# A change to a kernel

A Trainium2 kernel in raw Bass. Each change is traced through the code before it is run; then its result is given, and at the end why.

## The inputs

From the reference program:

~~~python
kernel_name = 'mk_xattn_ffn_d1_seqx_r4_da0f9e'
~~~

The reference program's inputs, by name, type and shape:

~~~text
x: float32 [2, 1024, 256]
ctx_1024: float32 [2, 77, 256]
mask_BxSxS2_ik0: int32 [2, 1024, 77]
L0_xattn_Wq: float32 [256, 256]
L0_xattn_bq: float32 [256]
L0_xattn_Wk: float32 [256, 256]
L0_xattn_bk: float32 [256]
L0_xattn_Wv: float32 [256, 256]
L0_xattn_bv: float32 [256]
L0_xattn_Wo: float32 [256, 256]
L0_xattn_bo: float32 [256]
L0_ffn_ln1_g: float32 [256]
L0_ffn_ln1_b: float32 [256]
L0_ffn_attn_w: float32 [256, 256]
L0_ffn_ln2_g: float32 [256]
L0_ffn_ln2_b: float32 [256]
L0_ffn_gate_w: float32 [8, 256]
L0_ffn_gate_proj: float32 [8, 1024, 256]
L0_ffn_up_proj: float32 [8, 1024, 256]
L0_ffn_down_proj: float32 [8, 256, 1024]
~~~

## The kernel

This version passes the check below. Parts that the changes do not touch are left out, as marked.

~~~python
from contextlib import ExitStack
import concourse.bass as bass
from concourse import mybir
F32 = mybir.dt.float32
F32R = mybir.dt.float32r
BF16 = mybir.dt.bfloat16
I32 = mybir.dt.int32
U32 = mybir.dt.uint32
ALU = mybir.AluOpType
ACT = mybir.ActivationFunctionType
AX_X = mybir.AxisListType.X
P = 128
BATCH, SEQ, D, KEYS = 2, 1024, 256, 77
HEADS, HD = 16, 16
KD = D // P
TOKENS = BATCH * SEQ
TILES = TOKENS // P
# ... lines 18 to 29 left out
EXPERTS, INTER, TOPK = 8, 1024, 2
IC = INTER // P
FULL_BLOCKS = TOKENS * TOPK // P
SOON, SOON_TILES, FIRST_BLOCKS = 4, 9, 6
BLOCKS = FULL_BLOCKS + EXPERTS - 1 + FIRST_BLOCKS
USUAL_BLOCKS = FULL_BLOCKS + EXPERTS // 2
SPARE = BLOCKS - FULL_BLOCKS
COUNTS = TILES + SOON
LIST_ROWS = EXPERTS * TOKENS + SPARE * P
LIST_COLS = LIST_ROWS // P
WCOLS = KD * 2 * INTER + IC * D
GU_COLS = KD * 2 * INTER
DN_COLS = WCOLS - GU_COLS
SPLIT = 2 * WCOLS
GATHERS = 4
LOADS = 4
SLOTS = 3
# ... lines 47 to 54 stand in the diff
def chunk_heads(c):
    width = min(P, SCORES - c * P)
    first = c * P // KEYS
    return first, (c * P + width - 1) // KEYS - first + 1
def head_columns():
    import numpy as np
# ... lines 61 to 71 left out
class Step(tuple):
    def __new__(cls, n, r, unroll):
        step = super().__new__(cls, (n, r))
        step.unroll = unroll
        return step
# ... lines 77 to 82 left out
def number(step):
    return step.unroll * step[0] + step[1]
LN1, XT, QK, PV, PROJ, LN2, MIX, LIST, SCATTER = range(9)
LAST = TILES - 1
DRAIN = LAST + PROJ - MIX
def number_is(tile, n):
    return isinstance(number(tile), int) and number(tile) == n
def in_drain(tile):
    return isinstance(number(tile), int) and number(tile) >= DRAIN
def within(tile, count):
    t = number(tile)
    return not isinstance(t, int) or 0 <= t < count
def wait_count(eng, sem, count):
    if not isinstance(count, int) or count > 0:
        eng.wait_ge(sem, count)
def wait_apart(eng, sem, count, met):
    eng.wait_ge(sem, count)
    eng.sem_inc(met, 1)
def pipeline(eng, body, count, lag, first, unroll=2, begin=0, spare=0):
    rounds = (count - first - spare) // unroll
    for i in range(begin, first):
        body(Step(i // unroll, i % unroll, unroll))
    with eng.Fori(first // unroll, first // unroll + rounds) as n:
        for r in range(unroll):
            body(Step(n, r, unroll))
    for i in range(first + unroll * rounds, count + lag):
        body(Step(i // unroll, i % unroll, unroll))
def xattn_moe(nc, x, ctx, mask, wqT, wkT, wvT, woT, awT, gwT, columns, bv, bo, slot_rows, experts, out):
    with ExitStack() as stack:
# ... lines 112 to 115 left out
        z2_rows = nc.dram_tensor("z2_rows", (TOKENS + P, D), F32).ap()
        out_rows = out.rearrange("b s d -> (b s) d")
        v_rows = nc.dram_tensor("v_rows", (SCORES, BATCH * VW), F32).ap()
        lists = nc.dram_tensor("lists", (LIST_ROWS, 2), I32).ap()
        psum = stack.enter_context(nc.psum_tensor("psum", [P, 8, 512], F32))
# ... lines 121 to 127 stand in the diff
            return qx_bank[:, D:D + EXPERTS] if in_drain(tile) else mix_bank[:, D:D + EXPERTS]
        def ranks_ps(tile):
            return small[0] if in_drain(tile) else o_bank[:, HEADS * VW:HEADS * VW + EXPERTS]
        ident = sb("ident", [P, P])
        below = sb("below", [P, P], BF16)
        ones = sb("ones", [P, P], BF16)
# ... lines 134 to 140 left out
        bv_sb = sb("bv", [P, D])
        bo_sb = sb("bo", [P, D])
# ... lines 143 to 152 left out
        rows = sb("rows", [P, GATHERS, D])
# ... lines 154 to 157 left out
        o_sb = sb("o_sb", [P, 2, D])
# ... lines 159 to 167 left out
        before = sb("before", [P, 2, EXPERTS], BF16)
# ... lines 169 to 177 left out
        zeros = sb("zeros", [P, D])
        J = BLOCKS + 1
# ... lines 180 to 182 left out
        cnt = sb("cnt", [1, EXPERTS])
        least = sb("least", [1, EXPERTS])
        over = sb("over", [1, COUNTS])
        missing = sb("missing", [1, EXPERTS])
# ... lines 187 to 212 left out
        blk = sb("blk", [P, BLOCKS, 2], I32)
        zg = rows
        gather_at = sb("gather_at", [P, GATHERS, 1], I32)
        add_at = sb("add_at", [P, 2, 1], I32)
# ... lines 217 to 220 left out
        so_far = sb("so_far", [P, 2, D])
# ... lines 222 to 229 left out
        x1_sb = tile_sb("x1_sb", [P, TILES, D])
        x_sb = tile_sb("x_sb", [P, TILES, D])
# ... lines 232 to 242 left out
        ctx_sb = tile_sb("ctx_sb", [P, BATCH, D])
        ctxT = tile_sb("ctxT", [P, KD, BATCH, KEYS])
        wq_sb, wk_sb, wv_sb, wo_sb, aw_sb = (tile_sb(n, [P, KD, D]) for n in ("wq", "wk", "wv", "wo", "aw"))
        xf, z, h = (tile_sb(n, [P, 2, D]) for n in ("xf", "z", "h"))
# ... lines 247 to 281 left out
        top_done, topi_done, topf_done, hot_done, chosen_done, before_done, tok_done, e2_done, rank_ps = (
            sem(n) for n in ("top_done", "topi_done", "topf_done", "hot_done", "chosen_done",
                             "before_done", "tok_done", "e2_done", "rank_ps"))
# ... lines 285 to 288 left out
        cnt_ps, tab, row_done, tab_done, due_done = (
            sem(n) for n in ("cnt_ps", "tab", "row_done", "tab_done", "due_done"))
        blk_in = [sem(f"blk_in{i}") for i in range(GATHERS)]
        zg_in = [sem(f"zg_in{i}") for i in range(GATHERS)]
        tb_ps, tb_done, tbh_done, tbl_done, g_ps, u_ps, silu_done, act_done, aT_ps, aTh_done, aTl_done, y_ps, y_done, added = (
            sem(n) for n in ("tb_ps", "tb_done", "tbh_done", "tbl_done", "g_ps", "u_ps", "silu_done", "act_done",
                             "aT_ps", "aTh_done", "aTl_done", "y_ps", "y_done", "added"))
        split_met, hop_step = sem("split_met"), sem("hop_step")
        dve_met, pool_met = sem("dve_met"), sem("pool_met")
        at_done, add_at_done, out_done = sem("at_done"), sem("add_at_done"), sem("out_done")
# ... lines 299 to 301 left out
        z2_tiles = z2_rows[0:TOKENS, :].rearrange("(b n p) d -> n b p d", b=2, p=P)
# ... lines 303 to 305 left out
        def late(tile):
            return isinstance(number(tile), int) and number(tile) >= SOON_TILES
# ... lines 308 to 310 left out
            return pair[:, number(tile) - SOON_TILES + 2, :, :] if late(tile) else pair[:, tile.par, :, :]
        early = [Step(0, n, GATHERS) for n in range(GATHERS)]
        def rows_T_bank(block_):
            return bank[6][:, D:2 * D] if number_is(block_, 1) else bank[6][:, 0:D]
        def weights(buffer, slot, width, at, cols):
            return buffer[:, bass.ds(slot * width + at, cols)]
# ... lines 317 to 326 stand in the diff
            return weights(split_w, slot, SPLIT, part * CHUNK, CHUNK)
        def low(slot, part):
            return weights(split_w, slot, SPLIT, WCOLS + part * CHUNK, CHUNK)
        def due_parts(eng, it, split):
            n = number(it)
            for back_, parts in ((1, LATE), (0, EARLY)):
                if isinstance(n, int) and not FIRST_BLOCKS - 1 <= n - back_ < BLOCKS:
                    continue
                with eng.If(eng.value_load(due_tab[0:1, bass.ds(n - back_, 1)], min_val=0, max_val=1)):
                    expert = eng.value_load(due_expert_tab[0:1, bass.ds(n - back_, 1)], min_val=1, max_val=EXPERTS - 1)
                    slot = eng.value_load(due_slot_tab[0:1, bass.ds(n - back_, 1)], min_val=0, max_val=SLOTS - 1)
                    split(slot, expert, parts)
# ... lines 339 to 342 left out
        def _(sp):
# ... lines 344 to 366 left out
            sp.dma_start(z2_rows[TOKENS:TOKENS + P, :], zeros[:, :]).then_inc(pad_out, 16)
            sp.wait_ge(v_in, 32)
            sp.dma_start(low_cols(0, 0, WCOLS), experts[0]).then_inc(w_in, 16)
            def store(t):
# ... lines 371 to 376 left out
                soon = not isinstance(number(t), int) or number(t) < SOON_TILES
# ... lines 378 to 380 left out
            def soon_lists():
                for par in range(2):
                    sp.wait_ge(listed[par], 16 * TOPK * ((SOON_TILES + 1 - par) // 2))
                for n in range(SOON):
                    sp.dma_start(blk[:, n], lists[n * P:(n + 1) * P, :]).then_inc(soon_in, 16)
# ... lines 386 to 388 left out
            pipeline(sp, store, SOON_TILES, TILES - SOON_TILES, 0)
            sp.wait_ge(w_in, 16)
            sp.sem_inc(raw_ready, 1)
            sp.wait_ge(acc_soon, 16 * SOON_TILES)
            sp.wait_ge(acc_out, 16 * (TILES - SOON_TILES))
            for e in range(1, EXPERTS):
                if e == SLOTS:
                    sp.wait_ge(due_done, 1)
                if e >= SLOTS:
                    sp.wait_ge(y_ps, sp.value_load(done_tab[0:1, e - SLOTS:e - SLOTS + 1], min_val=1, max_val=BLOCKS))
                    sp.sem_inc(split_met, 1)
# ... lines 400 to 403 left out
                sp.sem_inc(raw_ready, 1)
            every = sp.value_load(added_tab[0:1, 0:1], min_val=16 * USUAL_BLOCKS, max_val=16 * BLOCKS)
            sp.wait_ge(added, every)
            sp.sem_inc(out_done, 1)
        @block.gpsimd
        def _(pool):
# ... lines 410 to 418 left out
            nc.gpsimd.memset(missing[:, :], 0.0).then_inc(hop_step, 1)
# ... lines 420 to 425 left out
            nc.gpsimd.memset(ones[:, :], 1.0).then_inc(consts, 1)
            nc.gpsimd.memset(half_neg[:, :], -0.5).then_inc(consts, 1)
            nc.gpsimd.memset(v_heads[:, :, :, HD:VW], 1.0).then_inc(consts, 1)
            nc.gpsimd.memset(before[:, 0, :], 0.0).then_inc(consts, 1)
# ... lines 430 to 447 left out
            def root_x(g):
                group = slice(GROUP * g, GROUP * (g + 1))
                pool.wait_ge(var[0], GROUP * (g + 1))
                nc.gpsimd.tensor_scalar(var_eps_x[:, group], mv_x[:, group, 1], EPS, None, ALU.add).then_inc(eps[0], 1)
                pool.wait_ge(eps[0], g + 1)
                nc.gpsimd.tensor_tensor(rstd_x[:, group], var_eps_x[:, group], half_neg[:, :], ALU.pow).then_inc(rs[0], 1)
            def root(norm, t, used=None, used_count=0):
                par = t[1]
                wait_apart(pool, var[norm], number(t) + 1, pool_met)
                nc.gpsimd.tensor_scalar(var_eps[norm][:, par, 0:1], mv[norm][:, par, 1:2], EPS, None, ALU.add).then_inc(eps[norm], 1)
                width, steps_ = 1, 1
                if norm == 1:
                    width, steps_ = 2, 2
                    nc.gpsimd.tensor_scalar(var_eps[norm][:, par, 1:2], mv[norm][:, par, 1:2], 1.0 + EPS, EPS * EPS, ALU.mult, ALU.add).then_inc(eps[norm], 1)
# ... lines 462 to 465 left out
            def tiles(it):
                t0, t4, t5, t6, t7, t8 = (back(it, lag) for lag in (LN1, PROJ, LN2, MIX, LIST, SCATTER))
                if within(t6, TILES):
                    pool.wait_ge(h_done, number(t6) + 1)
                    nc.gpsimd.tensor_tensor(of(x_sb, t6), of(x1_sb, t6), h[:, t6[1], :], ALU.add).then_inc(acc_done, 1)
# ... lines 471 to 474 left out
                if within(t7, TILES):
# ... lines 476 to 478 left out
                    if number_is(t7, LAST):
                        pool.wait_ge(before_done, LAST)
                    nc.gpsimd.tensor_tensor(before[:, 1 - par, :], before[:, par, :], chosen[:, par, :], ALU.add).then_inc(before_done, 1)
                    if not late(t7):
                        wait_count(pool, listed[par], 16 * TOPK * t7[0])
                        pool.sem_inc(pool_met, 1)
                    nc.gpsimd.tensor_copy(pair_of(t7)[:, :, 0], of(tokens, t7)).then_inc(tok_done, 1)
                if number_is(t8, SOON_TILES):
                    pool.wait_ge(soon_in, 16 * SOON)
                if within(t8, TILES):
                    wait_apart(pool, pair_done, number(t8) + 1, pool_met)
                    for k in range(TOPK):
                        nc.gpsimd.indirect_dma_start(
                            lists, bass.IndirectOffsetOnAxis(ap=pos_of(t8)[:, k:k + 1], axis=0),
                            pair_of(t8)[:, k, :], None, bounds_check=LIST_ROWS - 1).then_inc(listed[t8[1]], 16)
# ... lines 494 to 497 left out
                if number_is(it, PV):
                    root_x(1)
                    root_x(2)
                if number_is(it, PV + 1):
# ... lines 502 to 514 left out
            def load_list(n, row):
                nc.gpsimd.dma_start(blk[:, n], lists[bass.ds(row, P), :]).then_inc(blk_in[n % GATHERS], 16)
            def soon_rows():
# ... lines 518 to 521 left out
                pool.sem_inc(pool_met, 1)
                for n in range(SOON):
                    nc.gpsimd.tensor_copy(gather_at[:, n, :], blk[:, n, 0:1]).then_inc(at_done, 1)
                for n in range(2):
                    gather_rows(n, n)
            def soon_sums():
# ... lines 528 to 530 left out
                for n in range(2):
                    nc.gpsimd.tensor_copy(add_at[:, n, :], blk[:, n, 0:1]).then_inc(add_at_done, 1)
                for n in range(2):
                    wait_apart(pool, add_at_done, n + 1, pool_met)
                    gather_sums(n)
            def gather_rows(n, place_):
                wait_apart(pool, at_done, n + 1, pool_met)
                nc.gpsimd.indirect_dma_start(
                    zg[:, place_, :], None, z2_rows,
                    bass.IndirectOffsetOnAxis(ap=gather_at[:, place_, :], axis=0),
                    bounds_check=TOKENS + P - 1).then_inc(zg_in[place_], 16)
            def gather_sums(par):
                nc.gpsimd.indirect_dma_start(
                    so_far[:, par, :], None, out_rows,
                    bass.IndirectOffsetOnAxis(ap=add_at[:, par, :], axis=0),
                    bounds_check=TOKENS - 1, oob_is_err=False).then_inc(read[par], 16)
            pipeline(pool, tiles, TILES, SCATTER, SCATTER)
# ... lines 548 to 551 left out
            def serve(it, only=None):
                has = member(only)
                b, s, c = back(it, 0), back(it, GATHERS + 1), back(it, GATHERS + 2)
                a = b if only is not None else back(it, -1)
                if has(a):
                    row = entry(pool, row_tab, a, 0, LIST_ROWS - P)
                    nc.gpsimd.dma_start(blk[:, number(a)], lists[bass.ds(row, P), :]).then_inc(blk_in[a[1]], 16)
                if has(b):
                    pool.wait_ge(blk_in[b[1]], 16 * b[0])
                    wait_count(pool, tb_ps, number(b) - GATHERS + 1)
# ... lines 562 to 588 stand in the diff
            act_e.dma_start(vecs[:, :, :], columns).then_inc(vecs_in, 16)
            act_e.dma_start(mask_raw[:, 0:GROUP, :].bitcast(I32), mask[:, 0:GROUP, :]).then_inc(mask_in[0], 16)
            act_e.dma_start(bo_sb[:, :], bo.partition_broadcast(P)).then_inc(bo_in, 16)
            act_e.dma_start(bv_sb[:, :], bv.partition_broadcast(P)).then_inc(bv_in, 16)
            act_e.dma_start(mask_raw[:, GROUP:TILES, :].bitcast(I32), mask[:, GROUP:TILES, :]).then_inc(mask_in[1], 16)
            act_e.dma_start(slots[:, :, :], slot_rows).then_inc(slots_in, 16)
# ... lines 595 to 597 left out
            def tiles(it):
                t0, t1, t2, t3, t4, t5, t6, t7 = (back(it, lag) for lag in (LN1, XT, QK, PV, PROJ, LN2, MIX, LIST))
                def weights_out(r):
# ... lines 601 to 603 left out
                    nc.scalar.activation(pT[:, t3[1], c0:c0 + n, :], bank[r][:, 0:n * P], ACT.Copy).then_inc(pT_done, 1)
                def exponentials(part):
                    c0, c1 = part * PART_HEADS * KEYS, (part + 1) * PART_HEADS * KEYS
                    act_e.wait_ge(s_done, 2 * number(t2) + part + 1)
# ... lines 608 to 618 left out
                if within(t1, TILES):
                    act_e.wait_ge(xnT_ps, number(t1) + 1)
                    nc.scalar.activation(xnT[:, t1[1], :, :], qx_bank[:, 0:D], ACT.Copy).then_inc(xnT_done, 1)
# ... lines 622 to 643 left out
                if isinstance(number(it), int):
                    for part in FIRST_HIGH.get(number(it), ()):
                        act_e.wait_ge(w_in, 16)
                        nc.scalar.activation(high(0, part), low(0, part).bitcast(F32), ACT.Copy).then_inc(hi_done, 1)
                if number_is(t3, LAST):
                    rows_T(early[0])
                    rows_T(early[1])
                if number_is(t4, LAST):
                    second_weight(back(it, MIX))
                    gated(0, early[0])
                    gated(1, early[0])
                if number_is(t5, LAST):
                    gated(0, early[1])
                    acts_T(early[0])
                    gated(1, early[1])
                if number_is(t6, LAST):
                    rows_T(early[2])
# ... lines 661 to 663 left out
                if within(t0, TILES):
                    if isinstance(number(t0), int):
# ... lines 666 to 669 left out
            def split(slot, expert, parts):
                act_e.wait_ge(raw_ready, expert + 1)
                act_e.sem_inc(split_met, 1)
                for part in parts:
                    nc.scalar.activation(high(slot, part), low(slot, part).bitcast(F32), ACT.Copy).then_inc(hi_done, 1)
# ... lines 675 to 680 left out
            def gated(half, b):
                act_e.wait_ge(g_ps, 2 * number(b) + half + 1)
                wait_count(act_e, act_done, 2 * number(b) - 1 + half)
                nc.scalar.activation(silu[:, half, :], bank[2 * half], ACT.Silu).then_inc(silu_done, 1)
            def acts_T(c):
                for half in range(2):
                    act_e.wait_ge(aT_ps, 2 * number(c) + half + 1)
                    wait_count(act_e, y_ps, number(c))
                    nc.scalar.activation(aT_hi[:, 4 * half:4 * half + 4, :], bank[4 + half], ACT.Copy).then_inc(aTh_done, 1)
            def experts_(it, only=None):
                a, b, c = back(it, 0), back(it, 1), back(it, 2)
                has = member(only)
                if has(b):
                    gated(0, b)
                if has(c):
                    acts_T(c)
                if has(b):
                    gated(1, b)
                if has(a):
# ... lines 700 to 702 left out
                if has(c):
                    due_parts(act_e, it, split)
            pipeline(act_e, tiles, TILES, LIST, SCATTER)
            pipeline(act_e, experts_, USUAL_BLOCKS, 2, 2 * GATHERS, GATHERS, 3)
            blocks_behind(act_e, experts_, 2)
        @block.vector
        def _(dve):
            dve.wait_ge(iota_done, 6)
            nc.vector.tensor_scalar(fill[:, :, 0], fill[:, :, 0], P - 1, TOKENS, ALU.bitwise_and, ALU.bitwise_or).then_inc(fill_done, 1)
            dve.wait_ge(ctxT_ps, 1)
            nc.vector.tensor_copy(ctxT[:, :, :, :], bank[0][:, 0:KD * BATCH * KEYS]).then_inc(ctxT_done, 1)
            def split(slot, expert, parts):
                for part in parts:
                    dve.wait_ge(hi_done, PARTS * expert + part + 1)
                    nc.vector.tensor_tensor(low(slot, part), low(slot, part).bitcast(F32), high(slot, part).bitcast(F32),
                                            ALU.subtract).then_inc(w_ready, 1)
# ... lines 719 to 727 left out
            def tiles(it):
                t2, t4, t5, t6, t7 = (back(it, lag) for lag in (QK, PROJ, LN2, MIX, LIST))
# ... lines 730 to 737 left out
                def bank_pair(part):
                    g0, g1 = part * PART_BANKS, (part + 1) * PART_BANKS
                    return psum[:, g0:g1, 0:BANK_SCORES].rearrange("p g (s k) -> p g s k", s=BANK_HEADS)
                def maxima(part):
                    h0, h1 = part * PART_HEADS, (part + 1) * PART_HEADS
                    nc.vector.reduce_max(s_max[:, t2[1], h0:h1].rearrange("p (g s) -> p g s", g=PART_BANKS), bank_pair(part), AX_X).then_inc(max_done, 1)
                def below_maxima(part):
                    h0, h1 = part * PART_HEADS, (part + 1) * PART_HEADS
                    dve.wait_ge(max_done, 2 * number(t2) + part + 1)
                    nc.vector.tensor_tensor(
                        s_sb[:, t2[1], h0 * KEYS:h1 * KEYS].rearrange("p (g s k) -> p g s k", g=PART_BANKS, s=BANK_HEADS), bank_pair(part),
# ... lines 749 to 757 left out
                if number_is(t5, LAST):
                    gated(0, early[0])
                    gated(1, early[0])
                if within(t4, TILES):
                    dve.wait_ge(orec_done, number(t4) + 1)
                    nc.vector.tensor_tensor(o_sb[:, t4[1], :].rearrange("p (h d) -> p h d", h=HEADS), o3[:, :, 0:HD],
                                            o_rec[:, t4[1], :].unsqueeze(2).to_broadcast([P, HEADS, HD]), ALU.mult).then_inc(o_done, 1)
# ... lines 765 to 770 stand in the diff
                    wait_apart(dve, s_ps, number(t2) + 1, dve_met)
                    maxima(0)
                    wait_count(dve, p_done, 2 * number(t2) - 2)
                    below_maxima(0)
                    maxima(1)
                    below_maxima(1)
                if number_is(it, QK):
                    values()
                if number_is(it, PV + 1):
                    shift_of(1)
                    shift_of(2)
                if number_is(it, PV + 2):
                    shift_of(3)
                if within(t4, TILES):
                    if isinstance(number(t4), int) and number(t4) == 0:
# ... lines 786 to 789 left out
                    nc.vector.tensor_tensor(of(x1_sb, t4), proj_bank, of(x1_sb, t4), ALU.add).then_inc(x1_done, 1)
                    wait_apart(dve, x1_done, number(t4) + 1, dve_met)
                    norm_stats(1, of(x1_sb, t4), t4)
                if within(t7, TILES):
                    dve.wait_ge(rank_ps, n)
                    nc.vector.tensor_tensor(place[:, par, :], ranks_ps(t7), list_base[:, :], ALU.add).then_inc(place_done, 1)
                if number_is(t7, SOON_TILES):
                    dve.wait_ge(place_done, n)
                    dve.wait_ge(hop_step, 4 + EXPERTS + 5)
                    nc.vector.tensor_scalar(missing[:, 0:1], place[0:1, par, 0:1], -1.0, float(SOON * P), ALU.mult, ALU.add).then_inc(missing_step, 1)
                    dve.wait_ge(missing_step, 1)
                    nc.vector.tensor_scalar(missing[:, 0:1], missing[:, 0:1], 0.0, None, ALU.max).then_inc(missing_step, 1)
                if within(t4, TILES):
                    norm_moments(1, t4)
                if within(t5, TILES):
                    dve.wait_ge(aw_ps, number(t5) + 1)
                    wait_count(dve, acc_done, number(t5) - 1)
                    nc.vector.tensor_tensor(h[:, t5[1], :], h_bank, xf[:, t5[1], :], ALU.add).then_inc(h_done, 1)
# ... lines 808 to 823 left out
                if within(t7, TILES):
                    dve.wait_ge(picked_done, n)
                    with nc.allow_low_precision(reason="one of eight is not 0: a whole number under 2^24"):
                        nc.vector.tensor_reduce(pos_of(t7), picked[:, par, :, :], AX_X, ALU.add)
                if number_is(t7, LAST):
                    other_weight(back(it, LIST + 1), TILES)
# ... lines 830 to 838 stand in the diff
                    pick, m = t6[1], number(t6) + 1
                    wait_apart(dve, lg_ps, m, dve_met)
                    nc.vector.max(top[:, pick, :], logits_ps(t6)).then_inc(top_done, 1)
                    wait_apart(dve, top_done, m, dve_met)
                    nc.vector.max_index(top_i[:, pick, :], top[:, pick, :], logits_ps(t6)).then_inc(topi_done, 1)
# ... lines 844 to 849 left out
                    nc.vector.tensor_tensor(chosen[:, pick, :], hot[:, pick, 0, :], hot[:, pick, 1, :], ALU.add).then_inc(chosen_done, 1)
                if within(t5, TILES):
                    wait_count(dve, z2_out[t5[1]], 16 * t5[0])
                    norm_apply(3, z2[:, t5[1], :], h[:, t5[1], :], t5, 0, z2_done)
                if number_is(t5, LAST):
                    acts_T(early[0])
                    gated(0, early[1])
                    gated(1, early[1])
# ... lines 858 to 871 stand in the diff
                    nc.vector.bn_stats(stats_x[:, t, :], x_sb[:, t, :]).then_inc(st[0], 1)
                for t in range(GROUP * g, GROUP * (g + 1)):
                    dve.wait_ge(st[0], t + 1)
                    nc.vector.bn_aggr(mv_x[:, t, :], stats_x[:, t, :]).then_inc(var[0], 1)
            def shift_of(g):
# ... lines 877 to 879 left out
            def chunk_values():
                dve.wait_ge(v_in, 32)
                dve.wait_ge(slots_in, 16)
                for c0, c1, rows_ in ((0, CHUNKS - 1, P), (CHUNKS - 1, CHUNKS, SCORES - (CHUNKS - 1) * P)):
                    shape = [rows_, c1 - c0, CHUNK_SLOTS, VW]
                    for b in range(BATCH):
                        nc.vector.tensor_tensor(v_chunks[0:rows_, c0:c1, b, :, :],
                                                v_flat[0:rows_, c0:c1, b, :].unsqueeze(2).to_broadcast(shape),
                                                slots[0:rows_, c0:c1, :].unsqueeze(3).to_broadcast(shape), ALU.mult).then_inc(v_split, 1)
            def values():
                dve.wait_ge(bv_in, 16)
                dve.wait_ge(v_ps, 1)
                for b in range(BATCH):
                    nc.vector.tensor_tensor(v_heads[0:KEYS, :, b, 0:HD],
                                            v_bank[b][0:KEYS, 0:D].rearrange("p (h d) -> p h d", h=HEADS),
                                            bv_sb[0:KEYS, :].rearrange("p (h d) -> p h d", h=HEADS), ALU.add).then_inc(v_done, 1)
            def add_bias(i):
                dve.wait_ge(x_in[i], 16)
                dve.wait_ge(bo_in, 16)
                nc.vector.tensor_tensor(x1_sb[:, GROUP * i:GROUP * (i + 1), :], x_sb[:, GROUP * i:GROUP * (i + 1), :],
                                        bo_sb[:, :].unsqueeze(1).to_broadcast([P, GROUP, D]), ALU.add).then_inc(xb_done, 1)
            def constants():
# ... lines 902 to 907 left out
                nc.vector.tensor_scalar(list_base[:, :], expert_f[:, :], float(TOKENS), None, ALU.mult).then_inc(router_const, 1)
# ... lines 909 to 916 left out
            for m in range(KD):
                for q in range(PAIR):
                    nc.vector.tensor_scalar(k_pair[:, :, m, q, :],
                                            bank[1][:, m * BATCH * KEYS:(m + 1) * BATCH * KEYS].rearrange("p (b k) -> p b k", b=BATCH),
                                            vecs[:, bk_c, m:m + 1], head_of[:, q:q + 1], ALU.add, ALU.mult).then_inc(k_done, 1)
# ... lines 922 to 924 left out
            add_bias(0)
            steps_done = [0]
            def step(*instructions):
                for instruction in instructions:
                    instruction.then_inc(tab, 1)
                steps_done[0] += len(instructions)
                dve.wait_ge(tab, steps_done[0])
# ... lines 932 to 938 stand in the diff
                step(nc.vector.tensor_tensor(nblk[:, :], nblk[:, :], least[:, :], ALU.max))
                step(nc.vector.tensor_tensor(cum_t[:, :, :], upto[:, :, :], nblk[:, :].unsqueeze(1).to_broadcast([1, EXPERTS, EXPERTS]), ALU.mult))
                step(nc.vector.tensor_reduce(cum[:, :], cum_t[:, :, :], AX_X, ALU.add))
                step(nc.vector.tensor_tensor(passed[:, :, :], steps[:, :].unsqueeze(2).to_broadcast([1, J, EXPERTS]),
                                             cum[:, :].unsqueeze(1).to_broadcast([1, J, EXPERTS]), ALU.is_ge))
                step(nc.vector.tensor_tensor(passed_n[:, :, :], passed[:, :, :], nblk[:, :].unsqueeze(1).to_broadcast([1, J, EXPERTS]), ALU.mult))
                step(nc.vector.tensor_reduce(e_of[:, :], passed[:, :, :], AX_X, ALU.add))
                step(nc.vector.tensor_reduce(b_of[:, :], passed_n[:, :, :], AX_X, ALU.add))
                step(nc.vector.scalar_tensor_tensor(r_of[:, :], e_of[:, :], float(TOKENS // P), steps[:, :], ALU.mult, ALU.add))
                step(nc.vector.tensor_tensor(r_of[:, :], r_of[:, :], b_of[:, :], ALU.subtract),
                     nc.vector.tensor_scalar(gap[:, :], passed[:, :, 0], missing[:, 0:1], missing[:, 0:1], ALU.mult, ALU.subtract))
                step(nc.vector.scalar_tensor_tensor(row_tab[:, :], r_of[:, :], float(P), gap[:, :], ALU.mult, ALU.add))
                dve.sem_inc(row_done, 1)
            def block_tables():
                step(nc.vector.tensor_scalar(e_of[:, :], e_of[:, :], float(EXPERTS - 1), None, ALU.min),
                     nc.vector.tensor_tensor(passed_n[:, :, :], passed[:, :, :], hop[:, :].unsqueeze(1).to_broadcast([1, J, EXPERTS]), ALU.mult),
                     nc.vector.tensor_scalar(present_tab[:, :], steps[:, :], cum[:, EXPERTS - 1:EXPERTS], None, ALU.is_lt),
                     nc.vector.tensor_scalar(added_tab[:, :], cum[:, EXPERTS - 1:EXPERTS], float(USUAL_BLOCKS), 16.0, ALU.max, ALU.mult),
# ... lines 957 to 959 left out
                with nc.allow_low_precision(reason="whole numbers under 3"):
                    step(nc.vector.tensor_scalar(wait_tab[:, :], e_of[:, :], 1.0, float(PARTS), ALU.add, ALU.mult),
                         nc.vector.tensor_reduce(parity_tab[:, :], passed_n[:, :, :], AX_X, ALU.add))
                dve.sem_inc(tab_done, 1)
            def due_tables():
                step(nc.vector.tensor_scalar(due[:, 0:EXPERTS - 1], ahead[:, 2:EXPERTS + 1], -2.0, None, ALU.add))
                step(nc.vector.scalar_tensor_tensor(due[:, 0:EXPERTS - 1], ahead[:, 0:EXPERTS - 1], 1.0, due[:, 0:EXPERTS - 1], ALU.add, ALU.max))
                coming = due[:, 0:EXPERTS - 1].unsqueeze(1).to_broadcast([1, J, EXPERTS - 1])
                step(nc.vector.tensor_tensor(due_at[:, :, 0:EXPERTS - 1], steps[:, :].unsqueeze(2).to_broadcast([1, J, EXPERTS - 1]), coming, ALU.is_equal))
                step(nc.vector.tensor_tensor(due_of[:, :, 0:EXPERTS - 1], due_at[:, :, 0:EXPERTS - 1],
                                             expert_f[0:1, 1:EXPERTS].unsqueeze(1).to_broadcast([1, J, EXPERTS - 1]), ALU.mult))
                with nc.allow_low_precision(reason="one of seven is not 0: a whole number under 8"):
                    step(nc.vector.tensor_reduce(due_tab[:, :], due_at[:, :, 0:EXPERTS - 1], AX_X, ALU.add),
                         nc.vector.tensor_reduce(due_expert_tab[:, :], due_of[:, :, 0:EXPERTS - 1], AX_X, ALU.add))
                    step(nc.vector.tensor_tensor(due_of[:, :, 0:EXPERTS - 1], due_at[:, :, 0:EXPERTS - 1],
                                                 slot_of[:, 1:EXPERTS].unsqueeze(1).to_broadcast([1, J, EXPERTS - 1]), ALU.mult))
                    step(nc.vector.tensor_reduce(due_slot_tab[:, :], due_of[:, :, 0:EXPERTS - 1], AX_X, ALU.add))
                dve.sem_inc(due_done, 1)
# ... lines 978 to 983 left out
            def acts_T(c):
                for half in range(2):
                    dve.wait_ge(aTh_done, 2 * number(c) + half + 1)
                    nc.vector.tensor_tensor(aT_lo[:, 4 * half:4 * half + 4, :], bank[4 + half].rearrange("p (i t) -> p i t", i=4),
                                            aT_hi[:, 4 * half:4 * half + 4, :].bitcast(F32), ALU.subtract).then_inc(aTl_done, 1)
            def gated(half, b):
# ... lines 990 to 992 left out
                nc.vector.tensor_tensor(act[:, half * 512:half * 512 + 512], bank[1 + 2 * half], silu[:, half, :], ALU.mult).then_inc(act_done, 1)
            def experts_(it, only=None):
                a, b, c, d = (back(it, lag) for lag in range(4))
                has = member(only)
                def weighted():
                    if has(d):
                        dve.wait_ge(y_ps, number(d) + 1)
                        wait_count(dve, added, 16 * (number(d) - 1))
# ... lines 1001 to 1011 stand in the diff
                if has(a):
                    rows_T(a)
                if number_is(it, 3):
                    block_tables()
                if number_is(it, 4):
                    due_tables()
                if has(c):
                    due_parts(dve, it, split)
            pipeline(dve, tiles, TILES, LIST, SCATTER + 2, begin=QK)
            pipeline(dve, experts_, USUAL_BLOCKS, 3, 2 * GATHERS, GATHERS, 3)
            blocks_behind(dve, experts_, 3)
        @block.tensor
        def _(pe):
            pe.wait_ge(consts, CONSTS)
            pe.wait_ge(ctx_in, 16)
            for k in range(KD):
                for b in range(BATCH):
                    at = (k * BATCH + b) * KEYS
                    last = nc.tensor.transpose(bank[0][:, at:at + KEYS], ctx_sb[0:KEYS, b, k * P:(k + 1) * P], ident[0:KEYS, 0:KEYS])
# ... lines 1031 to 1033 left out
            for m in range(2):
                for k in range(KD):
                    last = nc.tensor.matmul(bank[1][:, m * BATCH * KEYS:(m + 1) * BATCH * KEYS], wk_sb[:, k, m * P:(m + 1) * P],
                                            ctxT[:, k, :, :].rearrange("p b k -> p (b k)"), start=k == 0, stop=k == KD - 1)
            last.then_inc(k_ps, 1)
            def values():
                pe.wait_ge(wv_in, 16)
                for b in range(BATCH):
                    for k in range(KD):
                        last = nc.tensor.matmul(v_bank[b][0:KEYS, 0:D], ctxT[:, k, b, :], wv_sb[:, k, :], start=k == 0, stop=k == KD - 1)
                last.then_inc(v_ps, 1)
            def tiles(it):
                t1, t2, t3, t4, t5, t6, t7 = (back(it, lag) for lag in (XT, QK, PV, PROJ, LN2, MIX, LIST))
# ... lines 1047 to 1054 left out
                def weights_T(r):
                    for c in range(4 * r, min(4 * r + 4, CHUNKS)):
                        w = min(P, SCORES - c * P)
                        done = nc.tensor.transpose(bank[r][0:w, (c - 4 * r) * P:(c - 4 * r + 1) * P],
# ... lines 1059 to 1068 left out
                if within(t2, TILES):
                    n, par = number(t2), t2[1]
                    if isinstance(n, int) and n == 0:
# ... lines 1072 to 1079 left out
                    for r in range(ROW_GROUPS):
                        nc.tensor.matmul(bank[r][:, 0:BANK_SCORES], ident_b[:, :],
                                         of(masked, t2).unsqueeze(1).to_broadcast([P, BANK_HEADS, KEYS]), start=True, stop=False,
                                         skip_group_check=True)
                    for m in range(KD):
                        pe.wait_ge(q_done, KD * n + m + 1)
                        for r in range(ROW_GROUPS):
                            last = nc.tensor.matmul(bank[r][:, m * PAIR * KEYS:(m + 1) * PAIR * KEYS],
# ... lines 1088 to 1093 left out
                if within(t7, TILES):
# ... lines 1095 to 1099 left out
                    wait_count(pe, before_done, number(t7))
                    nc.tensor.matmul(ranks_ps(t7), below[:, :], chosen[:, par, :], start=True, stop=False)
                    nc.tensor.matmul(ranks_ps(t7), ones[:, :], before[:, par, :], start=False, stop=True).then_inc(rank_ps, 1)
# ... lines 1103 to 1150 left out
                if number_is(t3, LAST):
                    rows_T(early[0])
                    rows_T(early[1])
                if within(t3, TILES):
                    weights_T(2).then_inc(pT_ps, 1)
                    n, par = number(t3), t3[1]
                    if isinstance(n, int) and n == 0:
# ... lines 1158 to 1167 left out
                if number_is(t4, LAST):
# ... lines 1169 to 1172 left out
                    gate_up(0, early[0], first_weights())
                    gate_up(1, early[0], first_weights())
                if number_is(t5, LAST):
                    pe.wait_ge(tbl_done, 2)
                    gate_up(0, early[1], first_weights())
                    pe.wait_ge(h_done, TILES)
                    pe.wait_ge(place_done, DRAIN)
                    acts_T(early[0])
                    gate_up(1, early[1], first_weights())
                if number_is(t6, LAST):
                    pe.wait_ge(x1_done, TILES)
                    pe.wait_ge(place_done, LAST)
                    down(early[0], first_weights())
                    pe.wait_ge(topi_done, TILES)
                    rows_T(early[2])
# ... lines 1188 to 1195 left out
            def gate_up(half, b, parity):
                par, n = b.par, number(b)
                for which, sem_ in ((0, g_ps), (1, u_ps)):
                    wait_count(pe, silu_done if which == 0 else act_done, 2 * n - 1 + half)
                    for k in range(KD):
                        last = three_products(bank[2 * half + which], tb_hi[:, par, k, :], tb_lo[:, par, k, :], parity,
# ... lines 1202 to 1210 left out
            def slot_at(b):
                if isinstance(number(b), int) and number(b) < SOON:
                    return first_weights()
                return pe.value_load(parity_tab[0:1, bass.ds(number(b), 1)], min_val=0, max_val=SLOTS - 1)
            def acts_T(c):
                for half in range(2):
                    pe.wait_ge(act_done, 2 * number(c) + half + 1)
                    wait_count(pe, aTl_done, 2 * number(c) - 1 + half)
                    for i in range(4):
                        at = half * 512 + i * P
                        last = nc.tensor.transpose(bank[4 + half][:, i * P:(i + 1) * P], act[:, at:at + P], ident[:, :])
                    last.then_inc(aT_ps, 1)
            def down(c, slot):
                wait_count(pe, y_done, number(c))
                for i in range(IC):
                    if i % 4 == 0:
                        pe.wait_ge(aTl_done, 2 * number(c) + i // 4 + 1)
                    last = three_products(bank[7][:, 0:D], aT_hi[:, i, :], aT_lo[:, i, :], slot,
                                          GU_COLS + i * D, D, i == 0, i == IC - 1)
                last.then_inc(y_ps, 1)
            def experts_(it, only=None):
                a, b, c = back(it, 0), back(it, 1), back(it, 2)
                has = member(only)
                if has(b):
                    if number_is(b, SOON):
                        pe.wait_ge(tab_done, 1)
                    if isinstance(number(b), int) and number(b) < SOON:
                        ready = PARTS
                    else:
                        ready = pe.value_load(wait_tab[0:1, bass.ds(number(b), 1)], min_val=1, max_val=PARTS * EXPERTS)
                    parity = slot_at(b)
# ... lines 1242 to 1263 stand in the diff
def kernel(**inputs):
    import numpy as np
    import concourse.bacc as bacc
    from concourse.bass_utils import run_bass_kernel_spmd
    a = {k: np.asarray(v) for k, v in inputs.items()}
# ... lines 1269 to 1274 left out
    gate_up = np.stack([a["L0_ffn_gate_proj"], a["L0_ffn_up_proj"]], axis=1)
    gate_up = gate_up.reshape(EXPERTS, 2, INTER, KD, P).transpose(0, 4, 3, 1, 2).reshape(EXPERTS, P, KD * 2 * INTER)
    down = a["L0_ffn_down_proj"].reshape(EXPERTS, D, IC, P).transpose(0, 3, 2, 1).reshape(EXPERTS, P, IC * D)
    laid = {
# ... lines 1279 to 1281 left out
        "columns": np.stack([a[n].reshape(KD, P).T for n in per_column], axis=1),
        "bv": a["L0_xattn_bv"][by_strip], "bo": a["L0_xattn_bo"], "slot_rows": slot_rows(),
        "experts": np.concatenate([gate_up, down], axis=2),
# ... lines 1285 to 1291 left out
    result = nc.dram_tensor("out_x", (BATCH, SEQ, D), F32, kind="ExternalOutput").ap()
# ... lines 1293 to 1295 left out
~~~

## The check

Each version is built for the chip and then run in the instruction-level simulator with its race detector on. The run must end, and the outputs must be finite and agree with the reference within bounds. A version can fail by a data race, a semaphore race, a deadlock, NaN or inf, wrong values, a read of memory that it has not written, or a refusal by the build. The simulator fills memory that was never written with NaN and refuses most reads of bytes that still belong to an earlier tile.

## Change 1, to the kernel above

~~~diff
--- before.py
+++ after.py
@@ -47,8 +47,8 @@
 CHUNK = 1024
 PARTS = WCOLS // CHUNK
 EARLY, LATE = range(0, PARTS // 2), range(PARTS // 2, PARTS)
-FIRST_HIGH = {4: (0, 1), 5: (2,), 6: (3, 4), 7: (5,)}
-FIRST_LOW = {5: (0, 1), 6: (2,), 7: (3, 4), 8: (5,)}
+FIRST_HIGH = {7: (0, 1), 16: (2, 3), 17: (4, 5)}
+FIRST_LOW = {8: (0,), 9: (1,), 17: (2, 3), 18: (4, 5)}
 EPS = 1e-5
 NEG = -1e30
 SCALE = 1.0 / HD ** 0.5
@@ -121,7 +121,7 @@
         bank = [psum[:, i, :] for i in range(8)]
         v_bank = (bank[4], bank[7])
         mix_bank, o_bank, h_bank, qx_bank, proj_bank = bank[3], bank[4], bank[5][:, 0:D], bank[6], bank[7][:, 0:D]
-        small = [bank[7][:, D + i * EXPERTS:D + (i + 1) * EXPERTS] for i in range(2)]
+        small = [bank[7][:, D + i * EXPERTS:D + (i + 1) * EXPERTS] for i in range(1)]
         def rows_bank(tile):
             return qx_bank[:, 0:D] if in_drain(tile) else mix_bank[:, 0:D]
         def logits_ps(tile):
@@ -317,10 +317,14 @@
         def member(only):
             return lambda b: number(b) == only if only is not None else within(b, USUAL_BLOCKS)
         def blocks_behind(eng, body, lag):
-            for j in range(USUAL_BLOCKS, BLOCKS):
+            def from_block(j):
+                if j == BLOCKS:
+                    return
                 with eng.If(eng.value_load(present_tab[0:1, j:j + 1], min_val=0, max_val=1)):
                     for i in range(j, j + lag + 1):
                         body(Step(i // GATHERS, i % GATHERS, GATHERS), j)
+                    from_block(j + 1)
+            from_block(USUAL_BLOCKS)
         def entry(eng, table, b, low, high):
             return eng.value_load(table[0:1, bass.ds(number(b), 1)], min_val=low, max_val=high)
         def high(slot, part):
@@ -562,27 +566,36 @@
                     pool.sem_inc(pool_met, 1)
                     nc.gpsimd.tensor_copy(gather_at[:, b[1], :], blk[:, number(b), 0:1]).then_inc(at_done, 1)
                     gather_rows(number(b), b[1])
-                if has(c):
-                    wait_apart(pool, y_done, number(c) + 1, pool_met)
-                    nc.gpsimd.indirect_dma_start(
-                        out_rows, bass.IndirectOffsetOnAxis(ap=add_at[:, c.par, :], axis=0),
-                        y[:, c.par, :], None, bounds_check=TOKENS - 1, oob_is_err=False).then_inc(added, 16)
-                if number_is(s, 1):
+                if has(c) and not (isinstance(number(c), int) and number(c) < 2):
+                    add(c)
+                if has(s) and not (isinstance(number(s), int) and number(s) < SOON):
+                    sums(s)
+            def add(c):
+                wait_apart(pool, y_done, number(c) + 1, pool_met)
+                nc.gpsimd.indirect_dma_start(
+                    out_rows, bass.IndirectOffsetOnAxis(ap=add_at[:, c.par, :], axis=0),
+                    y[:, c.par, :], None, bounds_check=TOKENS - 1, oob_is_err=False).then_inc(added, 16)
+            def sums(s):
+                wait_count(pool, added, 16 * (number(s) - 1))
+                pool.sem_inc(pool_met, 1)
+                nc.gpsimd.tensor_copy(add_at[:, s.par, :], blk[:, number(s), 0:1]).then_inc(add_at_done, 1)
+                if isinstance(number(s), int) and number(s) < SOON:
                     pool.wait_ge(added, 16)
-                if has(s) and not (isinstance(number(s), int) and number(s) < 2):
-                    wait_count(pool, added, 16 * (number(s) - 1))
-                    pool.sem_inc(pool_met, 1)
-                    nc.gpsimd.tensor_copy(add_at[:, s.par, :], blk[:, number(s), 0:1]).then_inc(add_at_done, 1)
+                else:
                     earlier = entry(pool, earlier_tab, s, 16, 16 * BLOCKS)
                     pool.wait_ge(added, earlier)
-                    pool.sem_inc(pool_met, 1)
-                    wait_apart(pool, add_at_done, number(s) + 1, pool_met)
-                    gather_sums(s.par)
+                pool.sem_inc(pool_met, 1)
+                wait_apart(pool, add_at_done, number(s) + 1, pool_met)
+                gather_sums(s.par)
+            add(early[0])
+            sums(early[2])
             pool.wait_ge(row_done, 1)
             load_list(SOON, entry(pool, row_tab, Step(0, SOON, GATHERS), 0, LIST_ROWS - P))
             serve(Step(0, SOON, GATHERS))
+            add(early[1])
+            sums(early[3])
             pool.wait_ge(tab_done, 1)
-            pipeline(pool, serve, USUAL_BLOCKS, GATHERS + 2, 2 * GATHERS, GATHERS, SOON + 1, spare=1)
+            pipeline(pool, serve, USUAL_BLOCKS, GATHERS + 2, 3 * GATHERS, GATHERS, SOON + 1, spare=1)
             blocks_behind(pool, serve, GATHERS + 2)
         @block.scalar
         def _(act_e):
@@ -765,6 +778,11 @@
                 if number_is(t4, LAST):
                     rows_T(early[0])
                     rows_T(early[1])
+                if number_is(it, PROJ) or number_is(it, PROJ + 1):
+                    add_bias(number(it) - PROJ + 2)
+                if isinstance(number(it), int):
+                    for part in FIRST_LOW.get(number(it), ()):
+                        split(0, 0, (part,))
                 if within(t7, TILES):
                     par, n = t7[1], number(t7) + 1
                 if within(t2, TILES):
@@ -830,9 +848,6 @@
                     other_weight(t7, TILES)
                 elif within(t7, TILES) and not number_is(t7, LAST - 1):
                     other_weight(t7, n)
-                if isinstance(number(it), int):
-                    for part in FIRST_LOW.get(number(it), ()):
-                        split(0, 0, (part,))
                 if within(t4, TILES):
                     norm_apply(1, xf[:, t4[1], :], of(x1_sb, t4), t4, 0, xf_done)
                 if within(t6, TILES):
@@ -858,14 +873,13 @@
                 if number_is(t6, LAST):
                     rows_T(early[2])
                 if number_is(it, PV):
-                    chunk_values()
                     constants()
                     moments_x(1)
+                    chunk_values()
                     moments_x(2)
+                    add_bias(1)
                 if number_is(it, PV + 1):
                     moments_x(3)
-                if isinstance(number(it), int) and PV < number(it) <= PV + 3:
-                    add_bias(number(it) - PV)
             def moments_x(g):
                 dve.wait_ge(x_in[g], 16)
                 for t in range(GROUP * g, GROUP * (g + 1)):
@@ -932,7 +946,7 @@
             def row_table():
                 dve.wait_ge(cnt_ps, 1)
                 dve.wait_ge(missing_step, 2)
-                step(nc.vector.tensor_tensor(cnt[:, :], small[1][0:1, :], missing[:, :], ALU.add))
+                step(nc.vector.tensor_tensor(cnt[:, :], bank[4][0:1, 0:EXPERTS], missing[:, :], ALU.add))
                 step(nc.vector.tensor_tensor(passed_n[0:1, 0:COUNTS, :], cnt[:, :].unsqueeze(1).to_broadcast([1, COUNTS, EXPERTS]),
                                              over[:, :].unsqueeze(2).to_broadcast([1, COUNTS, EXPERTS]), ALU.is_gt))
                 step(nc.vector.tensor_reduce(nblk[:, :], passed_n[0:1, 0:COUNTS, :].rearrange("o t e -> o e t"), AX_X, ALU.add))
@@ -1001,11 +1015,11 @@
                         dve.wait_ge(read[d.par], 16 * (number(d) // 2 + 1) if isinstance(number(d), int) else 16 * (2 * d[0] + d[1] // 2 + 1))
                         nc.vector.scalar_tensor_tensor(y[:, d.par, :], bank[7][:, 0:D], blk[:, number(d), 1:2].bitcast(F32),
                                                        so_far[:, d.par, :], ALU.mult, ALU.add).then_inc(y_done, 1)
+                if number_is(it, 3):
+                    row_table()
                 weighted()
                 if has(c):
                     acts_T(c)
-                if number_is(it, 3):
-                    row_table()
                 if has(b):
                     gated(0, b)
                     gated(1, b)
@@ -1242,22 +1256,21 @@
                     pe.wait_ge(w_ready, ready)
                     pe.wait_ge(tbl_done, number(b) + 1)
                     gate_up(0, b, parity)
+                if number_is(it, 3):
+                    pe.wait_ge(tab, 1)
                 if has(c):
                     acts_T(c)
-                if number_is(it, 3):
-                    pe.wait_ge(before_done, TILES)
-                    pe.wait_ge(y_done, 1)
-                    nc.tensor.matmul(small[1], ones[:, :], before[:, 0, :], start=True, stop=True).then_inc(cnt_ps, 1)
                 if has(b):
                     parity = slot_at(b)
                     gate_up(1, b, parity)
                 if has(a):
                     rows_T(a)
-                if number_is(it, 3):
-                    pe.wait_ge(tab, 1)
                 if has(c):
                     down(c, slot_at(c))
             pipeline(pe, tiles, TILES, LIST, SCATTER)
+            pe.wait_ge(before_done, TILES)
+            pe.wait_ge(aTl_done, 2)
+            nc.tensor.matmul(bank[4][:, 0:EXPERTS], ones[:, :], before[:, 0, :], start=True, stop=True).then_inc(cnt_ps, 1)
             pipeline(pe, experts_, USUAL_BLOCKS, 2, 2 * GATHERS, GATHERS, 3)
             blocks_behind(pe, experts_, 2)
 _INS = ["x", "ctx", "mask", "wqT", "wkT", "wvT", "woT", "awT", "gwT", "columns", "bv", "bo", "slot_rows", "experts"]
~~~

### Trace

1. The hunks, in order.
 - FIRST_HIGH and FIRST_LOW: steps at which ACT and DVE split expert 0's six parts in slot 0 (`hi_done`, `w_ready`).
 - `small`: one entry instead of two, in bank 7.
 - `blocks_behind`: flat Ifs become nested Ifs over `present_tab`.
 - Pool: `add` and `sums` become functions. Blocks 0 to 3 are peeled around `serve(4)`, and `first` goes from 8 to 12 (`added`, `add_at`, `so_far`, `read`).
 - DVE tiles: `add_bias` 1 to 3 earlier, low splits moved up, `chunk_values` after `moments_x(1)`.
 - `row_table` reads `bank[4][0:1, 0:EXPERTS]` and runs before `weighted`.
 - PE: the count matmul goes to bank 4 after the tile pipeline, and `pe.wait_ge(tab, 1)` goes before `acts_T`.

2. Split schedule. WCOLS = 2·2·1024 + 8·256 = 6144, so PARTS = 6, and both tables name parts 0 to 5 once, in order. ACT runs `pipeline(act_e, tiles, TILES, LIST, SCATTER)`: integers 0–7, a loop over 8–15, integers 16–22. Keys 7, 16, 17 are integers. DVE has `first` = 10 and `begin` = 2: integers 2–9, loop 10–15, integers 16–22. Keys 8, 9, 17, 18 are integers. No part is skipped.

3. Can the moved split lock DVE and ACT? At DVE step 17, parts 2 and 3 wait for `hi_done` 3 and 4, issued by ACT in step 16 behind the exponentials of t2 = 14, whose `s_done` values come from DVE step 16. At step 18, parts 4 and 5 need ACT step 17, whose exponentials of tile 15 need DVE step 17. Each of these two steps' `hi_done` waits points one step back. The first use, `gate_up(0, early[0], ...)`, is at PE step 19, after DVE step 18. The lines of ACT between 622 and 643 are left out. `high` and `low` stay in slot 0, and every part is split no earlier than before. No cycle shows.

4. `add_bias`. Group 1 runs at the end of step 3, group 2 in step 4, group 3 in step 5; previously the ends of steps 4, 5, 6. Tile 4, the first of group 1, is used by `x1_done` at step 8. The calls still raise `xb_done` in order 1 to 4, none later, so a count waited for at 786–789 (left out) is met no later. `x_in[i]` is a load, and Pool's write of `x_sb` for tile 4 comes at step 10 behind `h_done`. Closed.

5. `chunk_values` later: does PE's PV for tile 0 at step 3 lie in a loop with it? In front of it now stand `constants()` and `moments_x(1)`. The latter waits only on `x_in[1]` and on `st[0]`, its own increments. Part of `constants` is left out; its printed instruction makes `list_base` from `expert_f`. No visible wait needs `v_split`.

6. Count matmul in bank 4. PE waits `before_done` 16 and `aTl_done` 2. Tile 15 has par 1, so its addition writes `before[:, 0, :]`, the row read. `aTl_done` 2 means DVE finished both halves of `acts_T(early[0])`; each waited for `aTh_done`, so ACT's read of bank 4 is over too. The last o_bank use precedes that transpose into the bank. Ranks in drain go to `small[0]`, bank 7. No other engine is in bank 4 then.

7. Who next writes bank 4? `acts_T(c)` with c = 1 at PE step 3, now after `pe.wait_ge(tab, 1)`. `tab` 1 is the completion of the first `step` in `row_table`, exactly the one that reads bank 4. In between, `gate_up(0, b)` for block 2 uses banks 0 and 1. ACT reads bank 4 for block 1 only after `aT_ps` 3. The Trainium skill's PSUM page says engines collide by bank and quadrant; these waits keep them apart. `start=True` clears bits of bank 4 only, where no accumulation is open. One PSUM and one SBUF input is legal for VectorE.

8. Does `tab` deadlock? `row_table` needs `cnt_ps`, issued before PE's expert pipeline, and `missing_step` 2, DVE's own from the tile phase. PE step 3 in front of the wait needs `tbl_done` 3, from `rows_T(early[2])` in the tile phase. The removed `pe.wait_ge(y_done, 1)` protected bank 7; `down(1)` keeps `wait_count(pe, y_done, 1)`. Closed.

9. Pool, by hand. `add(0)` waits `y_done` 1. DVE step 3 does `row_table`, then `weighted` with d = 0, needing `y_ps` 1 (from `down(early[0])`) and `read[0]` 16 (soon sums): nothing behind Pool's wait. `sums(2)`: `added` 16, copy to `add_at[:, 0]`, `add_at_done` 3, gather. Then `row_done`, already reachable. `serve(4)` waits `tb_ps` 1 and gathers. `add(1)` waits `y_done` 2, from DVE step 4, needing `y_ps` 2 from PE step 3. `sums(3)` waits `added` 32, `add_at_done` 4. Of Pool's work, PE step 4's `rows_T(4)` waits only for `serve(4)`, which is in front.

10. Overwrites. Is `add_at[:, 0]` rewritten while scatter 0 reads it? `wait_count(pool, added, 16 * (number(s) - 1))` gives 16 for s = 2 with only scatter 0 issued; for s = 3 it gives 32 with scatters 0 and 1. `so_far[0]` was read before `y_done` 1. DVE's block 2 writes `y[0]` after `added` 16 and waits `read[0]` 32. These counts have no later scatter in flight, so they are unambiguous.

11. Skipping and repeating. With `first` = 12, integer steps are 5–11: step 6 has c = 0, s = 1, skipped; step 7 has c = 1, s = 2, skipped; step 8 does `add(2)`, skips s = 3; step 9 does `add(3)`, `sums(4)`. Loop: (36−12−1)//4 = 5 rounds, steps 12–31, c from 6; tail 32–41, ending at c = 35. Each block is served once. `earlier_tab` is first read at s = 4, after `tab_done`.

12. Data for blocks 2 and 3: is `added` ≥ 16 enough? The first SOON = 4 blocks are expert 0's, so their tokens differ and no earlier sum is needed. A scatter beside another block's gather touches other rows. `blk[:, 2]` and `blk[:, 3]` arrive under `soon_in`, waited for at t8 = 9.

13. Nested Ifs. `present_tab` is steps < cum, so once 0 it stays 0; nesting runs the same bodies, j = 36 to 44, nine deep, with `j == BLOCKS` ending at 45. Register use in nesting cannot be counted from the printed lines. All engines using `blocks_behind` follow the same table.

14. Names: `small[1]` has no remaining printed use; `add` and `sums` are defined before `serve` is first called; `early[3]` exists.

15. No fault is found. The riskiest access is the count in bank 4, closed by `pe.wait_ge(aTl_done, 2)` before it and `pe.wait_ge(tab, 1)` ahead of the next transpose. Residual doubt lies in left-out waits and the nested Ifs. A pass is forecast.

Verdict before the run: it passes the check (chance of passing: 83 in 100).

### Result

The version failed with a semaphore race.

~~~text
SemaphoreRace: Pool (I-959) waits for semaphore $239 added >= 48, which can be met by Pool (I-929) (incremented it to 48) and also by Pool (I-957) (incremented it to 64): on hardware the wait may pass after either.
~~~

## Trying a fix

The message concerns `sums(4)` in serve step 9: its `wait_count` asks for `added` 16·(4−1) = 48. By position and count, I-929 is block 2's scatter and I-957 block 3's, issued just before. Formerly `gather_sums(3)` came between them; its full `read[1]` count, on which `y_done` 4 rests, followed scatter 2's increments on every engine. Moving `sums(3)` ahead of the pipeline, and skipping s = 3 in step 8, put gather 3 before scatter 2. Scatter 3 then follows neither the wait for 48 nor the increments it counts. DVE's block 4 wait for 48 is equally open. Scatter 3 must wait for 48; a wait just before `add(3)` supplies that for both. `sums(2)` and `sums(3)` already separate scatters 0, 1 and 2.

~~~diff
--- before.py
+++ after.py
@@ -567,4 +567,6 @@
                     nc.gpsimd.tensor_copy(gather_at[:, b[1], :], blk[:, number(b), 0:1]).then_inc(at_done, 1)
                     gather_rows(number(b), b[1])
+                if number_is(c, 3):
+                    wait_apart(pool, added, 48, pool_met)
                 if has(c) and not (isinstance(number(c), int) and number(c) < 2):
                     add(c)
~~~

At the new wait exactly scatters 0, 1 and 2 have been issued, so only all three meet 48. Scatter 3 comes after it, which also settles the later waits for 48 on Pool and DVE. From scatter 4 on, each gather again stands between neighbouring scatters. No deadlock arises, since scatter 2 needs nothing further from Pool. Step 9 is an integer step, so the test applies once. A second fault hidden in the nested Ifs or in left-out waits remains possible. Chance of passing: 85 in 100.

The patched version passed the check.

The run confirms that the wait before `add(3)` removes the reported race and that no other fault stops the check; the patched version was not run on a chip. The patch cures the fault: it restores an order that the regrouping took away. "Scatter 3 must wait for 48" is too strong, since a gather between scatters 2 and 3 had supplied that order. Their overlap is given up; the peeled blocks stay.

## Why change 1 failed

An increment that a wait does not count is safe when it is ordered after that wait, or after the increments that the wait counts. The Trainium skill's DMA page gives the ground: DMAs in flight that share a semaphore can satisfy a count early.

The same page shows what protected the old order. A gather issued from GpSimd raises its semaphore from all 16 engines, and each increment lands after that engine's earlier writes. A gather issued between two scatters, and complete before the second starts, therefore orders their increments. The loop's blocks keep such a gather, so they need no added wait.

On hardware the wait for 48 may pass while scatter 2 is still in flight, and Pool then rewrites `add_at[:, 0, :]`, an operand of scatter 2. DVE's rewrite of `y[:, 0, :]`, the other operand, also waits for `read[0]` at 48. Gather 4, issued after scatter 2, completes that count only after scatter 2's writes on every engine. Actual corruption was not shown by a run.

The trace in hindsight. Step 10 closed the count too soon: "These counts have no later scatter in flight, so they are unambiguous." That holds for Pool's waits at s = 2 and s = 3, the only Pool cases tried. At DVE's wait for 16 in block 2, scatter 1 may be in flight; that wait is safe because scatter 1 is issued only after Pool's own wait for 16. Step 11 then listed "step 9 does `add(3)`, `sums(4)`" and checked only that each block is served once and that `earlier_tab` is ready when first read; it did not ask which scatters were in flight at that wait.

Two printed lines settle it. DVE's `wait_count(dve, added, 16 * (number(d) - 1))` gives 32 for d = 3, which leaves scatter 2 out. And `has(s) and not (isinstance(number(s), int) and number(s) < SOON)` leaves step 8 with neither an `added` wait nor a gather after `add(2)`.

Step 12 treated a scatter in flight only as a matter of rows, not of the shared count. Step 15 put the residual doubt in left-out waits and the nested Ifs, though the deciding lines are printed. The patched version changes neither.

To carry over. When peeling or regrouping DMAs that share one semaphore, write down for every wait which DMAs may be in flight at that point, beyond the peeled blocks into the first ordinary step. A wait for the total through DMA k is unsafe if the increments of DMA k+1 are ordered neither after that wait nor after the increments that it counts. A gather that was moved away may have been what ordered them.
